# A change to a kernel

A Trainium2 kernel in Tile for eight cores. Each change is traced through the code before it is run; then its result is given, and at the end why.

## The inputs

From the reference program:

~~~python
kernel_name = 'mk_decoder_postln_d1_seqx_r8_07e46f'
~~~

The reference program's inputs, by name, type and shape, before any split over the cores:

~~~text
x: bfloat16 [4, 256, 256]
ctx_1024: bfloat16 [4, 256, 128]
L0_attn_w_qkv: bfloat16 [6144, 256]
L0_attn_w_o: bfloat16 [256, 2048]
L0_xattn_Wq: bfloat16 [128, 128]
L0_xattn_bq: bfloat16 [128]
L0_xattn_Wk: bfloat16 [128, 128]
L0_xattn_bk: bfloat16 [128]
L0_ffn_weight: bfloat16 [256, 256]
L0_ffn_gate_w: bfloat16 [8, 256]
L0_ffn_A_w: bfloat16 [8, 16, 256]
L0_ffn_B_w: bfloat16 [8, 256, 16]
~~~

## The kernel

This version passes the check below. Lines that stand in the diff are not repeated here, as marked.

~~~python
import functools
import numpy as np
import ml_dtypes
import concourse.bass as bass
from concourse import mybir
from concourse.masks import make_identity
from concourse.libnrt import (
    PhysicalAddress,
    get_dma_mask_from_physical,
    logical_to_physical_core_id,
    TRN2_NUM_CORES_PER_NODE,
)
from concourse.kernels.custom_comms.operand import DstId, remote_transfer
BF = mybir.dt.bfloat16
F = mybir.dt.float32
AF = mybir.ActivationFunctionType
ALU = mybir.AluOpType
AX = mybir.AxisListType
NODE = TRN2_NUM_CORES_PER_NODE
EPS = 1e-5
NEG = -1e30
HEADS = 4
CHIP = [list(range(8))]
@functools.cache
def phys_of(node_id):
    return [logical_to_physical_core_id(lg, node_id, trn_type="TRN2") for lg in range(NODE)]
def pick(mask, n, taken=0):
    free = [e for e in range(16) if (mask & ~taken) >> e & 1][:n]
    assert len(free) == n, (hex(mask), hex(taken), n)
    return sum(1 << e for e in free)
def input_shard_spec():
    return {
        "x": ("core_a", None, None),
        "ctx_1024": (("core_a", "core_b"), None, None),
        "L0_attn_w_o": (None, ("core_b", "hbm")),
    }
# ... lines 37 to 51 stand in the diff
    w = ins["L0_attn_w_qkv"]
    x = ins["x"][:, :, :].flatten_outer_dims()
# ... lines 54 to 65 stand in the diff
    ):
        def tp(name="tp"):
# ... lines 68 to 326 stand in the diff
                me = lg % 4
# ... lines 328 to 353 stand in the diff
            f2 = mm("f2")
            for t in range(2):
# ... lines 356 to 388 stand in the diff
                gs[:, 1:2],
                gw[:].rearrange("p (e o) -> p e o", o=1).broadcast_to([128, 8, 16]),
                ALU.mult,
                ALU.mult,
# ... lines 393 to 411 stand in the diff
                me = lg % 8
                pd = tab[lg - me]
                pa = PhysicalAddress.from_phys(pd)
                m = pick(get_dma_mask_from_physical(psrc, pd), n_fin)
# ... lines 416 to 426 stand in the diff
                if me == 0:
                    cc.wait_inc(s2, 8 * n_fin, acquire=[every[:]])
        SP.dma_start(out[0:512].rearrange("(r p) d -> p r d", p=128), every[:, 0:4])
        ACT.dma_start(out[512:1024].rearrange("(r p) d -> p r d", p=128), every[:, 4:8])
~~~

## The check

Each version is built for the chip and then run in the instruction-level simulator with its race detector on. The run must end, and the outputs must be finite and agree with the reference within bounds. A version can fail by a data race, a semaphore race, a deadlock, NaN or inf, wrong values, a read of memory that it has not written, or a refusal by the build. The simulator fills memory that was never written with NaN and refuses most reads of bytes that still belong to an earlier tile. Tile gives a tile its slot at its first write; tiles of one tag take their slots in the order in which the code first writes them, while other ready work may be reordered; a deadlock over slots is found when the kernel is built.

## Change 1, to the kernel above

~~~diff
--- before.py
+++ after.py
@@ -37,15 +37,14 @@
 def rope_tables():
     inv = (1.0 / 10000.0 ** (np.arange(0, 128, 2, dtype=np.float32) / 128)).astype(np.float32)
     ang = np.arange(256, dtype=np.float32)[None, :] * np.concatenate([inv, inv])[:, None]
-    sgn = np.where(np.arange(128) < 64, -1.0, 1.0).astype(np.float32)[:, None]
-    return np.cos(ang), np.sin(ang) * sgn
+    return np.concatenate([np.cos(ang), np.sin(ang)], axis=1).astype(ml_dtypes.bfloat16)
 def mask_tables():
     i = np.arange(128)[:, None]
     c = np.arange(128)[None, :]
     ok0 = (c <= i) & (c > i - 64)
     ok1 = ok0 | ((i < 64) & (c > 64 + i))
     z = np.float32(0.0)
-    return np.where(ok0, z, np.float32(NEG)), np.where(ok1, z, np.float32(NEG))
+    return np.concatenate([np.where(o, z, np.float32(NEG)) for o in (ok0, ok1)], axis=1).astype(ml_dtypes.bfloat16)
 def kernel(tc, ins, outs):
     nc = tc.nc
     PE, ACT, DVE, POOL, SP = nc.tensor, nc.scalar, nc.vector, nc.gpsimd, nc.sync
@@ -54,12 +53,6 @@
     wo = ins["L0_attn_w_o"][:, :]
     ctx = ins["ctx_1024"][:, :, :].flatten_outer_dims()
     out = outs[0][:, :, :].flatten_outer_dims()
-    cos, sin = rope_tables()
-    m0, m1 = mask_tables()
-    rope_np = np.concatenate([cos, sin], axis=1).astype(ml_dtypes.bfloat16)
-    mask_np = np.concatenate([m0, m1, m0, m1], axis=1).astype(ml_dtypes.bfloat16)
-    eye = np.eye(256, dtype=np.float32).reshape(2, 128, 256).transpose(1, 0, 2)
-    cen_np = np.stack([eye - 1.0 / 256, eye - 2.0 / 256], axis=1).reshape(128, 1024).astype(ml_dtypes.bfloat16)
     with (
         tc.tile_pool(name="sb", bufs=1) as sb,
         tc.tile_pool(name="ps", bufs=1, space=bass.MemoryType.PSUM) as ps,
@@ -68,259 +61,243 @@
             return ps.tile([128, 1024], BF, name=name, tag="tp", bufs=2)
         def mm(name="mm"):
             return ps.tile([128, 512], F, name=name, tag="mm", bufs=6)
-        ACT.preload_act_table_set("natural_log_exp_and_others")
-        idn = sb.tile([128, 128], BF, name="idn")
+        def S(name, shape, dt=BF):
+            return sb.tile(shape, dt, name=name)
+        def warm(n):
+            acc = mm("warm")
+            for _ in range(n):
+                PE.matmul(acc[:], hot[:, 0:128], hot[:], start=True, stop=True)
+        hot = S("hot", [128, 512])
+        DVE.memset(hot[:], 0.0)
+        idn = S("idn", [128, 128])
         make_identity(nc, idn[:])
-        every = sb.tile([128, 8, 256], BF, name="every")
-        POOL.memset(every[:], 0.0)
-        xn = sb.tile([128, 4, 256], BF, name="xn")
+        xn = S("xn", [128, 4, 256])
         SP.dma_start(xn[:], x.rearrange("(t p) d -> p t d", p=128))
         pid = SP.partition_id()
         j = pid % 4
-        wn = sb.tile([128, 12, 256], BF, name="wn")
+        wn = S("wn", [128, 12, 256])
         for i in range(3):
             SP.dma_start(
                 wn[:, 4 * i : 4 * i + 4, :],
                 w[bass.ds(j * 512 + 2048 * i, 512), :].rearrange("(t p) d -> p t d", p=128),
             )
-        xo = sb.tile([128, 256], BF, name="xo")
+        xo = S("xo", [128, 256])
         SP.dma_start(xo[:], x[bass.ds(j * 128, 128), :])
-        ctxn = sb.tile([128, 2, 128], BF, name="ctxn")
+        won = S("won", [128, 2, 512])
+        SP.dma_start(won[:], wo.rearrange("(t p) i -> p t i", p=128))
+        ctxn = S("ctxn", [128, 2, 128])
         ACT.dma_start(ctxn[:], ctx.rearrange("(t p) d -> p t d", p=128))
-        wqk = sb.tile([128, 2, 128], BF, name="wqk")
+        wqk = S("wqk", [128, 2, 128])
         ACT.dma_start(wqk[:, 0, :], ins["L0_xattn_Wq"][:, :])
         ACT.dma_start(wqk[:, 1, :], ins["L0_xattn_Wk"][:, :])
-        bqk = sb.tile([128, 2], BF, name="bqk")
+        bqk = S("bqk", [128, 2])
         ACT.dma_start(bqk[:, 0:1], ins["L0_xattn_bq"][:].rearrange("(p o) -> p o", o=1))
         ACT.dma_start(bqk[:, 1:2], ins["L0_xattn_bk"][:].rearrange("(p o) -> p o", o=1))
-        rope = sb.tile([128, 2, 256], BF, name="rope")
-        POOL.dma_start(rope[:], nc.inline_tensor(rope_np, name="rope_tab")[:, :].rearrange("p (a n) -> p a n", a=2))
-        mask = sb.tile([128, 512], BF, name="mask")
-        POOL.dma_start(mask[:], nc.inline_tensor(mask_np, name="mask_tab")[:, :])
-        cen = sb.tile([128, 2, 2, 256], BF, name="cen")
-        POOL.dma_start(cen[:], nc.inline_tensor(cen_np, name="cen_tab")[:, :].rearrange("p (a t n) -> p a t n", a=2, t=2))
-        won = sb.tile([128, 2, 512], BF, name="won")
-        POOL.dma_start(won[:], wo.rearrange("(t p) i -> p t i", p=128))
-        fwn = sb.tile([128, 2, 256], BF, name="fwn")
+        ACT.preload_act_table_set("natural_log_exp_and_others")
+        rope = S("rope", [128, 2, 256])
+        POOL.dma_start(rope[:], nc.inline_tensor(rope_tables(), name="rope_tab")[:, :].rearrange("p (a n) -> p a n", a=2))
+        fwn = S("fwn", [128, 2, 256])
         POOL.dma_start(fwn[:], ins["L0_ffn_weight"][:, :].rearrange("(t p) h -> p t h", p=128))
-        an = sb.tile([128, 256], BF, name="an")
+        mask = S("mask", [128, 256])
+        POOL.dma_start(mask[:], nc.inline_tensor(mask_tables(), name="mask_tab")[:, :])
+        an = S("an", [128, 256])
         POOL.dma_start(an[:], ins["L0_ffn_A_w"][:, :, :].flatten_outer_dims())
-        gn = sb.tile([8, 256], BF, name="gn")
+        gn = S("gn", [8, 256])
         POOL.dma_start(gn[:], ins["L0_ffn_gate_w"][:, :])
-        bn = sb.tile([128, 2, 8, 16], BF, name="bn")
+        bn = S("bn", [128, 2, 8, 16])
         for t in range(2):
             POOL.dma_start(bn[:, t], ins["L0_ffn_B_w"][:, t * 128 : t * 128 + 128, :].rearrange("e p r -> p e r"))
+        every = S("every", [128, 8, 256])
+        cen = S("cen", [128, 2, 2, 256])
+        DVE.memset(every[:], 0.0)
         C = cen[:, 0]
         IC = cen[:, 1]
-        xT = sb.tile([128, 2, 512], BF, name="xT")
-        pt = tp()
-        for k in range(2):
-            for t in range(4):
-                PE.transpose(pt[:, (k * 4 + t) * 128 : (k * 4 + t) * 128 + 128], xn[:, t, k * 128 : k * 128 + 128], idn[:])
-        DVE.tensor_copy(xT[:].rearrange("p k n -> p (k n)"), pt[:])
-        wT = sb.tile([128, 2, 1536], BF, name="wT")
-        qk = sb.tile([128, 2, HEADS, 512], BF, name="qk")
-        qs = sb.tile([128, 2, HEADS, 512], BF, name="qs")
-        t1 = sb.tile([128, 2, HEADS, 512], BF, name="t1")
-        t2 = sb.tile([128, 2, HEADS, 512], BF, name="t2")
-        qr = sb.tile([128, 2, HEADS, 512], BF, name="qr")
-        v = sb.tile([128, 4, 512], BF, name="v")
+        DVE.memset(cen[:, 0], -1.0 / 256)
+        DVE.memset(cen[:, 1], -2.0 / 256)
+        for a in range(2):
+            for t in range(2):
+                DVE.tensor_scalar(cen[:, a, t, t * 128 : t * 128 + 128], idn[:], -(a + 1.0) / 256, None, ALU.add)
+        xT = S("xT", [128, 2, 512])
+        wT = S("wT", [128, 3, 2, 512])
+        qk = S("qk", [128, 2, 2, 2, 512])
+        tt1 = S("tt1", [128, 2, 2, 2, 1024])
+        qr = S("qr", [128, 2, 2, 2, 512])
+        v = S("v", [128, 4, 512])
+        vm = S("vm", [128, 2, 512])
+        woT = S("woT", [128, HEADS, 256])
+        yp = S("yp", [128, 4, 2, 128])
+        zr = S("zr", [128, 4, 2, 128])
+        fin = S("fin", [128, 256])
+        oT = S("oT", [128, HEADS, 512])
+        nmax = S("nmax", [128, 4, 4], F)
+        ssum = S("ssum", [128, 4, 4], F)
+        srec = S("srec", [128, 4, 4], F)
+        pe_ = S("pexp", [128, 4, 4, 128])
+        pn = S("pnrm", [128, 4, 4, 128])
+        pT = S("pT", [128, 4, 4, 128])
         def transpose_w(i):
             pt = tp()
             for k in range(2):
                 for t in range(4):
-                    PE.transpose(
-                        pt[:, (k * 4 + t) * 128 : (k * 4 + t) * 128 + 128],
-                        wn[:, 4 * i + t, k * 128 : k * 128 + 128],
-                        idn[:],
-                    )
-            DVE.tensor_copy(wT[:, :, i * 512 : i * 512 + 512], pt[:].rearrange("p (k n) -> p k n", k=2))
-        def project_qk(i):
-            for h in range(HEADS):
+                    if i == 2:
+                        dst = pt[:, (k * 4 + t) * 128 : (k * 4 + t) * 128 + 128]
+                    else:
+                        g = (k * 2 + t // 2) * 256
+                        dst = pt[:, g : g + 256].rearrange("p (a h f) -> p h a f", h=2, a=2)[:, t % 2]
+                    PE.transpose(dst, wn[:, 4 * i + t, k * 128 : k * 128 + 128], idn[:])
+            DVE.tensor_copy(wT[:, i].rearrange("p k n -> p (k n)"), pt[:])
+        def project(i, hp):
+            for a in range(2):
                 acc = mm()
                 for k in range(2):
-                    PE.matmul(
-                        acc[:],
-                        wT[:, k, i * 512 + h * 128 : i * 512 + h * 128 + 128],
-                        xT[:, k, :],
-                        start=k == 0,
-                        stop=k == 1,
-                    )
-                ACT.activation(qk[:, i, h, :], acc[:], AF.Copy, scale=(128.0**-0.5 if i == 0 else 1.0))
-                if h % 2 == 1:
-                    hh = slice(h - 1, h + 1)
-                    SP.dma_start(qs[0:64, i, hh, :], qk[64:128, i, hh, :])
-                    SP.dma_start(qs[64:128, i, hh, :], qk[0:64, i, hh, :])
+                    o = hp * 256 + a * 128
+                    PE.matmul(acc[:], wT[:, i, k, o : o + 128], xT[:, k, :], start=k == 0, stop=k == 1)
+                ACT.activation(qk[:, i, hp, a, :], acc[:], AF.Copy, scale=(128.0**-0.5 if i == 0 else 1.0))
         def rotate(i, hp):
-            hh = slice(2 * hp, 2 * hp + 2)
-            vw = lambda a: a[:, i, hh, :].rearrange("p h (b n) -> p (h b) n", b=2)
-            tab = lambda a: rope[:, a : a + 1, :].broadcast_to([128, 4, 256])
-            DVE.tensor_tensor(vw(t1), vw(qk), tab(0), ALU.mult)
-            DVE.tensor_tensor(vw(t2), vw(qs), tab(1), ALU.mult)
-            DVE.tensor_tensor(vw(qr), vw(t1), vw(t2), ALU.add)
-        transpose_w(0)
-        project_qk(0)
-        transpose_w(1)
-        project_qk(1)
-        transpose_w(2)
-        for t in range(4):
-            acc = mm()
-            for k in range(2):
-                PE.matmul(acc[:], xT[:, k, t * 128 : t * 128 + 128], wT[:, k, 1024:1536], start=k == 0, stop=k == 1)
-            ACT.copy(v[:, t, :], acc[:])
-        vm = sb.tile([128, 2, 512], BF, name="vm")
-        vv = v[:].rearrange("p (b t) n -> p b t n", t=2)
-        SP.dma_start(vm[0:64], vv[0:64, :, 1, :])
-        SP.dma_start(vm[64:128], vv[64:128, :, 0, :])
-        woT = sb.tile([128, HEADS, 256], BF, name="woT")
-        pt = tp()
-        for h in range(HEADS):
-            for t in range(2):
-                PE.transpose(pt[:, h * 256 + t * 128 : h * 256 + t * 128 + 128], won[:, t, h * 128 : h * 128 + 128], idn[:])
-        DVE.tensor_copy(woT[:].rearrange("p h n -> p (h n)"), pt[:])
-        ctxT = sb.tile([128, 256], BF, name="ctxT")
-        wqkT = sb.tile([128, 256], BF, name="wqkT")
-        pt = tp()
-        for t in range(2):
-            PE.transpose(pt[:, t * 128 : t * 128 + 128], ctxn[:, t, :], idn[:])
-            PE.transpose(pt[:, 256 + t * 128 : 256 + t * 128 + 128], wqk[:, t, :], idn[:])
-        DVE.tensor_copy(ctxT[:], pt[:, 0:256])
-        DVE.tensor_copy(wqkT[:], pt[:, 256:512])
-        bqkf = sb.tile([128, 2], F, name="bqkf")
-        POOL.tensor_copy(bqkf[:], bqk[:])
-        acc = mm()
-        cq = sb.tile([128, 2, 256], BF, name="cq")
-        for t in range(2):
-            PE.matmul(acc[:, t * 256 : t * 256 + 256], wqkT[:, t * 128 : t * 128 + 128], ctxT[:], start=True, stop=True)
-            ACT.activation(cq[:, t, :], acc[:, t * 256 : t * 256 + 256], AF.Identity, bias=bqkf[:, t : t + 1])
-        acc = mm()
-        for t in range(2):
-            PE.matmul(acc[:, t * 256 : t * 256 + 256], cq[:, 0, t * 128 : t * 128 + 128], cq[:, 1, :], start=True, stop=True)
-        cmax = sb.tile([128, 2], F, name="cmax")
-        DVE.tensor_reduce(cmax[:], acc[:].rearrange("p (t n) -> p t n", t=2), AX.X, ALU.max, negate=True)
-        cexp = sb.tile([128, 2, 256], BF, name="cexp")
-        csum = sb.tile([128, 2], F, name="csum")
-        for t in range(2):
-            ACT.activation(cexp[:, t, :], acc[:, t * 256 : t * 256 + 256], AF.Exp, bias=cmax[:, t : t + 1], accum_out=csum[:, t : t + 1])
-        crec = sb.tile([128, 2], F, name="crec")
-        DVE.reciprocal(crec[:], csum[:])
-        catt = sb.tile([128, 2, 256], BF, name="catt")
-        for t in range(2):
-            DVE.scalar_tensor_tensor(catt[:, t, :], cexp[:, t, :], crec[:, t : t + 1], IC[:, t, :], ALU.mult, ALU.add)
-        acc = mm()
-        mT = sb.tile([128, 2, 256], BF, name="mT")
-        for o in range(2):
-            for t in range(2):
-                PE.matmul(acc[:, o * 256 : o * 256 + 256], C[:, t, o * 128 : o * 128 + 128], catt[:, t, :], start=t == 0, stop=t == 1)
-        ACT.copy(mT[:].rearrange("p t n -> p (t n)"), acc[:])
-        ffn = sb.tile([128, 2, 392], BF, name="ffn")
-        acc = mm()
-        for o in range(2):
-            dst = acc[:, o * 256 : o * 256 + 256]
-            for t in range(2):
-                PE.matmul(dst, fwn[:, t, o * 128 : o * 128 + 128], C[:, t, :], start=t == 0, stop=False)
-            PE.matmul(dst, idn[:], C[:, o, :], start=False, stop=True)
-        ACT.copy(ffn[:, :, 0:256], acc[:].rearrange("p (t n) -> p t n", t=2))
-        pt = tp()
-        for o in range(2):
-            PE.transpose(pt[:, o * 136 : o * 136 + 128], an[:, o * 128 : o * 128 + 128], idn[:])
-            PE.transpose(pt[:, o * 136 + 128 : o * 136 + 136], gn[:, o * 128 : o * 128 + 128], idn[0:8, 0:8])
-        DVE.tensor_copy(ffn[:, :, 256:392], pt[:, 0:272].rearrange("p (t n) -> p t n", t=2))
-        acc = mm()
-        for t in range(2):
-            PE.matmul(acc[:, 0:256], bn[:, t].rearrange("p e r -> p (e r)"), C[:, t, :], start=t == 0, stop=t == 1)
-        lb = sb.tile([128, 256], BF, name="lb")
-        ACT.activation(lb[:], acc[:, 0:256], AF.Copy, scale=16.0)
-        bigU = sb.tile([128, 2, 512], BF, name="bigU")
-        bigF = sb.tile([128, 2, 392], BF, name="bigF")
-        POOL.tensor_copy(bigU[:, :, 256:512], C)
-        acc = mm()
-        for o in range(2):
-            for t in range(2):
-                PE.matmul(acc[:, o * 256 : o * 256 + 256], mT[:, t, o * 128 : o * 128 + 128], C[:, t, :], start=t == 0, stop=t == 1)
-        ACT.copy(bigU[:, :, 0:256], acc[:].rearrange("p (t n) -> p t n", t=2))
-        for o in range(2):
-            acc = mm()
-            for t in range(2):
-                PE.matmul(acc[:, 0:392], mT[:, t, o * 128 : o * 128 + 128], ffn[:, t, :], start=t == 0, stop=t == 1)
-            ACT.copy(bigF[:, o, :], acc[:, 0:392])
-        yp = sb.tile([128, 4, 2, 128], BF, name="yp")
-        zr = sb.tile([128, 4, 2, 128], BF, name="zr")
-        fin = sb.tile([128, 256], BF, name="fin")
-        oT = sb.tile([128, HEADS, 512], BF, name="oT")
-        nmax = sb.tile([128, 2, 8], F, name="nmax")
-        ssum = sb.tile([128, 2, 8], F, name="ssum")
-        srec = sb.tile([128, 2, 8], F, name="srec")
-        pe_ = sb.tile([128, 2, 8, 128], BF, name="pexp")
-        pn = sb.tile([128, 2, 8, 128], BF, name="pnrm")
-        pT = sb.tile([128, 2, 8, 128], BF, name="pT")
-        with tc.collective(replica_groups=CHIP, shared_outs=[zr[:], every[:]], sems=2) as cc:
-            s1, s2 = cc.sems
-            for i in range(2):
-                rotate(i, 0)
-            for i in range(2):
-                rotate(i, 1)
+            src = qk[:, i, hp].rearrange("p a (b n) -> p (a b) n", b=2)
+            dst = tt1[:, i, hp].rearrange("p s (g n) -> p s g n", n=256)
+            for s in range(2):
+                DVE.tensor_tensor(dst[:, s], src, rope[:, s : s + 1, :].broadcast_to([128, 4, 256]), ALU.mult)
+            t = tt1[:, i, hp].rearrange("p s (a n) -> p s a n", a=2)
+            POOL.tensor_tensor(qr[:, i, hp, 0], t[:, 0, 0], t[:, 1, 1], ALU.subtract)
+            DVE.tensor_tensor(qr[:, i, hp, 1], t[:, 0, 1], t[:, 1, 0], ALU.add)
+        def project_v():
+            for t in range(4):
+                acc = mm()
+                for k in range(2):
+                    PE.matmul(acc[:], xT[:, k, t * 128 : t * 128 + 128], wT[:, 2, k, :], start=k == 0, stop=k == 1)
+                ACT.copy(v[:, t, :], acc[:])
+            vv = v[:].rearrange("p (b t) n -> p b t n", t=2)
+            SP.dma_start(vm[0:64], vv[0:64, :, 1, :])
+            SP.dma_start(vm[64:128], vv[64:128, :, 0, :])
+        def transpose_wo():
+            pt = tp()
+            for h in range(HEADS):
+                for t in range(2):
+                    PE.transpose(pt[:, h * 256 + t * 128 : h * 256 + t * 128 + 128], won[:, t, h * 128 : h * 128 + 128], idn[:])
+            DVE.tensor_copy(woT[:].rearrange("p h n -> p (h n)"), pt[:])
+        ctxT = S("ctxT", [128, 512])
+        bqkf = S("bqkf", [128, 2], F)
+        cq = S("cq", [128, 2, 256])
+        cmax = S("cmax", [128, 2], F)
+        csum = S("csum", [128, 2], F)
+        crec = S("crec", [128, 2], F)
+        cexp = S("cexp", [128, 2, 256])
+        catt = S("catt", [128, 2, 256])
+        mT = S("mT", [128, 2, 256])
+        ffn = S("ffn", [128, 2, 392])
+        lb = S("lb", [128, 256])
+        bigU = S("bigU", [128, 2, 512])
+        bigF = S("bigF", [128, 2, 392])
+        def ctx_transpose():
+            pt = tp()
+            for t in range(2):
+                PE.transpose(pt[:, t * 128 : t * 128 + 128], ctxn[:, t, :], idn[:])
+                PE.transpose(pt[:, 256 + t * 128 : 256 + t * 128 + 128], wqk[:, t, :], idn[:])
+            DVE.tensor_copy(ctxT[:], pt[:, 0:512])
+            DVE.tensor_copy(bqkf[:], bqk[:])
+        def ctx_project():
+            acc = mm()
+            for t in range(2):
+                PE.matmul(acc[:, t * 256 : t * 256 + 256], ctxT[:, 256 + t * 128 : 384 + t * 128], ctxT[:, 0:256], start=True, stop=True)
+                ACT.activation(cq[:, t, :], acc[:, t * 256 : t * 256 + 256], AF.Identity, bias=bqkf[:, t : t + 1])
+        def ctx_softmax():
+            acc = mm()
+            for t in range(2):
+                PE.matmul(acc[:, t * 256 : t * 256 + 256], cq[:, 0, t * 128 : t * 128 + 128], cq[:, 1, :], start=True, stop=True)
+            DVE.tensor_reduce(cmax[:], acc[:].rearrange("p (t n) -> p t n", t=2), AX.X, ALU.max, negate=True)
+            for t in range(2):
+                ACT.activation(cexp[:, t, :], acc[:, t * 256 : t * 256 + 256], AF.Exp, bias=cmax[:, t : t + 1], accum_out=csum[:, t : t + 1])
+            DVE.reciprocal(crec[:], csum[:])
+            for t in range(2):
+                DVE.scalar_tensor_tensor(catt[:, t, :], cexp[:, t, :], crec[:, t : t + 1], IC[:, t, :], ALU.mult, ALU.add)
+        def ctx_map():
+            acc = mm()
+            for o in range(2):
+                for t in range(2):
+                    PE.matmul(acc[:, o * 256 : o * 256 + 256], C[:, t, o * 128 : o * 128 + 128], catt[:, t, :], start=t == 0, stop=t == 1)
+            ACT.copy(mT[:].rearrange("p t n -> p (t n)"), acc[:])
+        def ffn_mats():
+            acc = mm()
+            for o in range(2):
+                dst = acc[:, o * 256 : o * 256 + 256]
+                for t in range(2):
+                    PE.matmul(dst, fwn[:, t, o * 128 : o * 128 + 128], C[:, t, :], start=t == 0, stop=False)
+                PE.matmul(dst, idn[:], C[:, o, :], start=False, stop=True)
+            ACT.copy(ffn[:, :, 0:256], acc[:].rearrange("p (t n) -> p t n", t=2))
+            pt = tp()
+            for o in range(2):
+                PE.transpose(pt[:, o * 136 : o * 136 + 128], an[:, o * 128 : o * 128 + 128], idn[:])
+                PE.transpose(pt[:, o * 136 + 128 : o * 136 + 136], gn[:, o * 128 : o * 128 + 128], idn[0:8, 0:8])
+            DVE.tensor_copy(ffn[:, :, 256:392], pt[:, 0:272].rearrange("p (t n) -> p t n", t=2))
+        def lora_mats():
+            acc = mm()
+            for t in range(2):
+                PE.matmul(acc[:, 0:256], bn[:, t].rearrange("p e r -> p (e r)"), C[:, t, :], start=t == 0, stop=t == 1)
+            ACT.activation(lb[:], acc[:, 0:256], AF.Copy, scale=16.0)
+        def big_mats():
+            acc = mm()
+            for o in range(2):
+                for t in range(2):
+                    PE.matmul(acc[:, o * 256 : o * 256 + 256], mT[:, t, o * 128 : o * 128 + 128], C[:, t, :], start=t == 0, stop=t == 1)
+            ACT.copy(bigU[:, :, 0:256], acc[:].rearrange("p (t n) -> p t n", t=2))
+            for o in range(2):
+                acc = mm()
+                for t in range(2):
+                    PE.matmul(acc[:, 0:392], mT[:, t, o * 128 : o * 128 + 128], ffn[:, t, :], start=t == 0, stop=t == 1)
+                if o == 0:
+                    DVE.tensor_copy(bigF[:, o, :], acc[:, 0:392])
+                else:
+                    ACT.copy(bigF[:, o, :], acc[:, 0:392])
+        def scores(hp):
+            accs = [mm("S"), mm("S")]
+            m2 = mask[:].rearrange("p (o n) -> p o n", o=1).broadcast_to([128, 2, 256])
+            for hl in range(2):
+                PE.matmul(accs[hl][:], idn[:], m2, start=True, stop=False, skip_group_check=True)
+            g = dict(start=False, stop=True, skip_group_check=True)
             for b in range(2):
-                for hp in range(2):
-                    acc = mm("S")
-                    PE.matmul(acc[:], idn[:], mask[:], start=True, stop=False, skip_group_check=True)
-                    for hl in range(2):
-                        h = 2 * hp + hl
-                        q = qr[:, 0, h, b * 256 : b * 256 + 256]
-                        kk = qr[:, 1, h, b * 256 : b * 256 + 256]
-                        s0 = hl * 256
-                        g = dict(start=False, stop=True, skip_group_check=True)
-                        PE.matmul(acc[:, s0 : s0 + 128], q[:, 0:128], kk[:, 0:128], **g)
-                        s0 += 128
-                        PE.matmul(acc[:, s0 : s0 + 64], q[:, 128:256], kk[:, 128:192], **g)
-                        PE.matmul(acc[0:64, s0 + 64 : s0 + 128], q[:, 128:192], kk[:, 64:128], **g)
-                        PE.matmul(acc[64:128, s0 + 64 : s0 + 128], q[:, 192:256], kk[:, 192:256], **g)
-                    sl = slice(4 * hp, 4 * hp + 4)
-                    DVE.tensor_reduce(nmax[:, b, sl], acc[:].rearrange("p (t n) -> p t n", t=4), AX.X, ALU.max, negate=True)
-                    for t in range(4):
-                        i = 4 * hp + t
-                        ACT.activation(
-                            pe_[:, b, i, :],
-                            acc[:, t * 128 : t * 128 + 128],
-                            AF.Exp,
-                            bias=nmax[:, b, i : i + 1],
-                            accum_out=ssum[:, b, i : i + 1],
-                        )
-                    DVE.reciprocal(srec[:, b, sl], ssum[:, b, sl])
-                    for t in range(4):
-                        i = 4 * hp + t
-                        DVE.tensor_scalar(pn[:, b, i, :], pe_[:, b, i, :], srec[:, b, i : i + 1], None, ALU.mult)
-                pt = tp("pT")
-                for i in range(8):
-                    PE.transpose(pt[:, i * 128 : i * 128 + 128], pn[:, b, i, :], idn[:])
-                DVE.tensor_copy(pT[:, b].rearrange("p t n -> p (t n)"), pt[:])
-                for hp in range(2):
-                    acc = mm("O")
-                    for hl in range(2):
-                        h = 2 * hp + hl
-                        hs = slice(h * 128, h * 128 + 128)
-                        o0 = hl * 256
-                        pa, pb = pT[:, b, 2 * h, :], pT[:, b, 2 * h + 1, :]
-                        va, vb = v[:, 2 * b, hs], v[:, 2 * b + 1, hs]
-                        PE.matmul(acc[:, o0 : o0 + 128], va, pa, start=True, stop=True)
-                        PE.matmul(acc[:, o0 + 128 : o0 + 192], vm[:, b, hs], pb[:, 0:64], start=True, stop=True)
-                        PE.matmul(acc[:, o0 + 192 : o0 + 256], vb, pb[:, 64:128], start=True, stop=True)
-                    ACT.copy(oT[:, 2 * hp : 2 * hp + 2, b * 256 : b * 256 + 256], acc[:].rearrange("p (h n) -> p h n", h=2))
-                acc = mm("Y")
-                for t in range(2):
-                    for h in range(HEADS):
-                        PE.matmul(
-                            acc[:, t * 256 : t * 256 + 256],
-                            woT[:, h, t * 128 : t * 128 + 128],
-                            oT[:, h, b * 256 : b * 256 + 256],
-                            start=h == 0,
-                            stop=h == HEADS - 1,
-                        )
-                DVE.tensor_copy(
-                    yp[:, 2 * b : 2 * b + 2].rearrange("p c t n -> p t c n"),
-                    acc[:].rearrange("p (t c n) -> p t c n", t=2, c=2),
+                for o, qa, qn, ka, kn, c in ((0, 0, 128, 0, 128, 0), (0, 128, 128, 128, 64, 128), (0, 128, 64, 64, 64, 192), (64, 192, 64, 192, 64, 192)):
+                    for a in range(2):
+                        for hl in range(2):
+                            P = slice(hl * 64, hl * 64 + 64)
+                            q = qr[P, 0, hp, a, b * 256 + qa : b * 256 + qa + qn]
+                            kk = qr[P, 1, hp, a, b * 256 + ka : b * 256 + ka + kn]
+                            PE.matmul(accs[hl][o : o + qn, b * 256 + c : b * 256 + c + kn], q, kk, **g)
+            return accs
+        def softmax(u, acc):
+            DVE.tensor_reduce(nmax[:, u], acc[:].rearrange("p (t n) -> p t n", t=4), AX.X, ALU.max, negate=True)
+            for t in range(4):
+                ACT.activation(
+                    pe_[:, u, t, :], acc[:, t * 128 : t * 128 + 128], AF.Exp, bias=nmax[:, u, t : t + 1], accum_out=ssum[:, u, t : t + 1]
                 )
-            n_eng = 4
+        def normalize(u):
+            DVE.reciprocal(srec[:, u], ssum[:, u])
+            for t in range(4):
+                DVE.tensor_scalar(pn[:, u, t, :], pe_[:, u, t, :], srec[:, u, t : t + 1], None, ALU.mult)
+            pt = tp("pT")
+            for t in range(4):
+                PE.transpose(pt[:, t * 128 : t * 128 + 128], pn[:, u, t, :], idn[:])
+            DVE.tensor_copy(pT[:, u].rearrange("p t n -> p (t n)"), pt[:, 0:512])
+        def apply_v(h):
+            acc = mm("O")
+            hs = slice(h * 128, h * 128 + 128)
+            for b in range(2):
+                o0 = b * 256
+                pa, pb = pT[:, h, 2 * b, :], pT[:, h, 2 * b + 1, :]
+                va, vb = v[:, 2 * b, hs], v[:, 2 * b + 1, hs]
+                PE.matmul(acc[:, o0 : o0 + 128], va, pa, start=True, stop=True)
+                PE.matmul(acc[:, o0 + 128 : o0 + 192], vm[:, b, hs], pb[:, 0:64], start=True, stop=True)
+                PE.matmul(acc[:, o0 + 192 : o0 + 256], vb, pb[:, 64:128], start=True, stop=True)
+            ACT.copy(oT[:, h, :], acc[:])
+        yacc = []
+        def output_y(h):
+            if h == 0:
+                yacc.extend([mm("Y"), mm("Y")])
+            for t in range(2):
+                PE.matmul(yacc[t][:], woT[:, h, t * 128 : t * 128 + 128], oT[:, h, :], start=h == 0, stop=h == HEADS - 1)
+        def send_y(cc, sem):
+            DVE.tensor_copy(yp[:, :, 0, :], yacc[0][:].rearrange("p (c n) -> p c n", c=4))
+            ACT.copy(yp[:, :, 1, :], yacc[1][:].rearrange("p (c n) -> p c n", c=4))
             for arm in tc.SwitchCoreId([mybir.EngineType.Pool], n=4 * NODE):
                 lg, psrc = arm.logical % NODE, arm.pa.phys
                 tab = phys_of(arm.node_id_4 & 1)
@@ -328,26 +305,73 @@
                 taken, tr = 0, []
                 for i in range(4):
                     pd = tab[lg - me + i]
-                    m = pick(get_dma_mask_from_physical(psrc, pd), n_eng, taken)
+                    m = pick(get_dma_mask_from_physical(psrc, pd), 4, taken)
                     taken |= m
                     pa = PhysicalAddress.from_phys(pd)
                     tr.append(
                         remote_transfer(
-                            dst_ids=[DstId(rid=pa.rid, pnc=pa.pnc)],
-                            dma_engine_mask=m,
-                            remote_sem=s1.sem,
-                            src=yp[:, i],
-                            dst=zr[:, me],
+                            dst_ids=[DstId(rid=pa.rid, pnc=pa.pnc)], dma_engine_mask=m, remote_sem=sem.sem, src=yp[:, i], dst=zr[:, me]
                         )
                     )
                 cc.remote_dma_fused(tr)
-            cc.wait_inc(s1, 4 * n_eng, acquire=[zr[:]])
+        warm(5)
+        pt = tp()
+        for k in range(2):
+            for t in range(4):
+                PE.transpose(pt[:, (k * 4 + t) * 128 : (k * 4 + t) * 128 + 128], xn[:, t, k * 128 : k * 128 + 128], idn[:])
+        DVE.tensor_copy(xT[:].rearrange("p k n -> p (k n)"), pt[:])
+        ctx_transpose()
+        ctx_project()
+        transpose_w(0)
+        ctx_softmax()
+        project(0, 0)
+        transpose_w(1)
+        project(1, 0)
+        rotate(0, 0)
+        rotate(1, 0)
+        project(0, 1)
+        project(1, 1)
+        transpose_w(2)
+        with tc.collective(replica_groups=CHIP, shared_outs=[zr[:], every[:]], sems=2) as cc:
+            s1, s2 = cc.sems
+            a0, a1 = scores(0)
+            softmax(0, a0)
+            rotate(0, 1)
+            project_v()
+            softmax(1, a1)
+            normalize(0)
+            rotate(1, 1)
+            transpose_wo()
+            normalize(1)
+            a2, a3 = scores(1)
+            apply_v(0)
+            softmax(2, a2)
+            apply_v(1)
+            softmax(3, a3)
+            normalize(2)
+            output_y(0)
+            output_y(1)
+            ctx_map()
+            apply_v(2)
+            normalize(3)
+            output_y(2)
+            apply_v(3)
+            output_y(3)
+            send_y(cc, s1)
+            ffn_mats()
+            POOL.tensor_scalar(bigU[:, :, 256:512], C, EPS**0.5, None, ALU.mult)
+            lora_mats()
+            big_mats()
             zps = mm("z")
+            PE.matmul(zps[:, 0:256], hot[:, 0:128], hot[:, 0:256], start=True, stop=False, skip_group_check=True)
+            for t in range(2):
+                PE.matmul(zps[:, t * 128 : t * 128 + 128], xo[:, t * 128 : t * 128 + 128], idn[:], start=False, stop=False, skip_group_check=True)
+            epsq = S("epsq", [128, 1], F)
+            DVE.memset(epsq[:], EPS * EPS)
+            cc.wait_inc(s1, 16, acquire=[zr[:]])
             for p in range(4):
-                PE.matmul(zps[:, 0:256], idn[:], zr[:, p].rearrange("p t n -> p (t n)"), start=p == 0, stop=False, skip_group_check=True)
-            for t in range(2):
-                PE.matmul(zps[:, t * 128 : t * 128 + 128], xo[:, t * 128 : t * 128 + 128], idn[:], start=False, stop=True, skip_group_check=True)
-            zT = sb.tile([128, 2, 128], BF, name="zT")
+                PE.matmul(zps[:, 0:256], idn[:], zr[:, p].rearrange("p t n -> p (t n)"), start=False, stop=p == 3, skip_group_check=True)
+            zT = S("zT", [128, 2, 128])
             ACT.copy(zT[:, 0, :], zps[:, 0:128])
             DVE.tensor_copy(zT[:, 1, :], zps[:, 128:256])
             f1 = mm("f1")
@@ -356,33 +380,28 @@
                 PE.matmul(f1[:], zT[:, t, :], bigU[:, t, :], start=t == 0, stop=t == 1)
             for t in range(2):
                 PE.matmul(f2[:, 0:392], zT[:, t, :], bigF[:, t, :], start=t == 0, stop=False, skip_group_check=True)
-            junk = sb.tile([128, 256], BF, name="junk")
-            su = sb.tile([128, 8], F, name="su")
-            ACT.activation(junk[:], f1[:, 0:256], AF.Square, accum_out=su[:, 0:1])
-            st = sb.tile([128, 6], F, name="st")
-            ag = sb.tile([128, 2], F, name="ag")
-            DVE.bn_stats(st[:], f1[:, 256:512])
-            DVE.bn_aggr(ag[:], st[:])
+            junk = S("junk", [128, 512])
+            su = S("su", [128, 8], F)
+            ACT.activation(junk[:], f1[:], AF.Square, accum_out=su[:, 0:1])
             gt = f2[:, 384:392]
-            mx = sb.tile([128, 8], F, name="mx")
+            mx = S("mx", [128, 8], F)
             DVE.max(mx[:], gt)
-            gm = sb.tile([128, 8], F, name="gm")
+            gm = S("gm", [128, 8], F)
             DVE.tensor_scalar(gm[:], gt, mx[:, 0:1], None, ALU.subtract)
-            msk = sb.tile([128, 8], F, name="msk")
+            msk = S("msk", [128, 8], F)
             DVE.tensor_scalar(msk[:], gt, mx[:, 1:2], None, ALU.is_ge)
-            e1 = sb.tile([128, 1], F, name="e1")
-            DVE.tensor_scalar(e1[:], ag[:, 1:2], EPS, EPS, ALU.add, ALU.mult)
-            v2 = sb.tile([128, 4], F, name="v2")
-            DVE.scalar_tensor_tensor(v2[:, 0:1], su[:, 0:1], 1.0 / 256, e1[:], ALU.mult, ALU.add)
-            ACT.activation(v2[:, 1:2], v2[:, 0:1], AF.Ln)
+            v2 = S("v2", [128, 4], F)
+            ACT.activation(v2[:, 1:2], su[:, 0:1], AF.Ln, scale=1.0 / 256, bias=epsq[:])
             ACT.activation(v2[:, 2:3], v2[:, 1:2], AF.Exp, scale=-0.5)
-            ge = sb.tile([128, 8], F, name="ge")
+            ge = S("ge", [128, 8], F)
             ACT.activation(ge[:], gm[:], AF.Exp, scale=v2[:, 2:3])
-            gw = sb.tile([128, 8], F, name="gw")
-            gs = sb.tile([128, 2], F, name="gs")
+            e2 = S("e2", [128, 1], F)
+            DVE.tensor_scalar(e2[:], su[:, 0:1], EPS / 256, EPS**3, ALU.mult, ALU.add)
+            gw = S("gw", [128, 8], F)
+            gs = S("gs", [128, 2], F)
             DVE.scalar_tensor_tensor(gw[:], ge[:], 1.0, msk[:], ALU.mult, ALU.mult, accum_out=gs[:, 0:1])
             DVE.reciprocal(gs[:, 1:2], gs[:, 0:1])
-            tt = sb.tile([128, 8, 16], BF, name="tt")
+            tt = S("tt", [128, 8, 16])
             DVE.scalar_tensor_tensor(
                 tt[:],
                 f2[:, 256:384].rearrange("p (e r) -> p e r", e=8),
@@ -393,19 +412,16 @@
             )
             pt = tp("tT")
             PE.transpose(pt[:, 0:128], tt[:].rearrange("p e r -> p (e r)"), idn[:])
-            tT = sb.tile([128, 128], BF, name="tT")
+            tT = S("tT", [128, 128])
             DVE.tensor_copy(tT[:], pt[:, 0:128])
             PE.matmul(f2[:, 0:256], tT[:], lb[:], start=False, stop=True, skip_group_check=True)
-            ACT.activation(junk[:], f2[:, 0:256], AF.Square, accum_out=su[:, 1:2])
-            e2 = sb.tile([128, 1], F, name="e2")
-            DVE.tensor_scalar(e2[:], v2[:, 0:1], EPS, None, ALU.mult)
-            v3 = sb.tile([128, 4], F, name="v3")
-            DVE.scalar_tensor_tensor(v3[:, 0:1], su[:, 1:2], 1.0 / 256, e2[:], ALU.mult, ALU.add)
-            ACT.activation(v3[:, 1:2], v3[:, 0:1], AF.Ln)
+            ACT.activation(junk[:, 0:256], f2[:, 0:256], AF.Square, accum_out=su[:, 1:2])
+            v3 = S("v3", [128, 4], F)
+            ACT.activation(v3[:, 1:2], su[:, 1:2], AF.Ln, scale=1.0 / 256, bias=e2[:])
             ACT.activation(v3[:, 2:3], v3[:, 1:2], AF.Exp, scale=-0.5)
             ACT.activation(fin[:, 0:128], f2[:, 0:128], AF.Copy, scale=v3[:, 2:3])
             DVE.tensor_scalar(fin[:, 128:256], f2[:, 128:256], v3[:, 2:3], None, ALU.mult)
-            n_fin = 4
+            n_fin = 8
             for arm in tc.SwitchCoreId([mybir.EngineType.Pool], n=4 * NODE):
                 lg, psrc = arm.logical % NODE, arm.pa.phys
                 tab = phys_of(arm.node_id_4 & 1)
@@ -416,11 +432,7 @@
                 cc.remote_dma_fused(
                     [
                         remote_transfer(
-                            dst_ids=[DstId(rid=pa.rid, pnc=pa.pnc)],
-                            dma_engine_mask=m,
-                            remote_sem=s2.sem,
-                            src=fin[:],
-                            dst=every[:, me],
+                            dst_ids=[DstId(rid=pa.rid, pnc=pa.pnc)], dma_engine_mask=m, remote_sem=s2.sem, src=fin[:], dst=every[:, me]
                         )
                     ]
                 )
~~~

### Trace

1. Hunks in order.
 - `rope_tables` drops the sign and returns [128,512] bf16. `mask_tables` returns [128,256].
 - The host `cen_np`/`eye` constants go; `cen` is built on DVE.
 - Prologue: `hot`, moved loads, and `every` cleared by DVE.
 - The q and k weights of `L0_attn_w_qkv` are permuted, the `qs` swap DMAs are removed, and `tt1` is new.
 - Scores are split by head, with K=64 on partition halves. Softmax, V and Y run per head; Y uses two banks of tag "mm".
 - The context/FFN maps become functions called in a new order.
 - Exchange one keeps 4 engines, with wait value 16. `zps` starts with a zero matmul.
 - The variance is folded into `bigU`, `epsq` and `e2`. `n_fin` goes from 4 to 8.

2. Rope and weight permutation. For i=0, t=1, k=0, g=0; `"p (a h f) -> p h a f"` indexed `[:, 1]` gives columns a*128+64+f. Head 1 therefore has its low half at 64..127 and its high half at 192..255. t=2 and t=3 use g=256, and k=1 with t=3 uses g=768, ending at 1024, which is the tile's width. `project` with o=hp*256+a*128 yields partitions h*64+f for half a. The angle on partition p uses `inv` twice over 64, so frequency f serves both heads. Runs of 64 bf16 starting on 4-byte boundaries are the case in which, by the Trainium skill's PSUM page, a 2-byte transpose puts each element at its own address.

3. Does `rotate` give the same sign as before? Old low half: x0*cos + x1*(-sin); old high half: x1*cos + x0*sin. New: `t[:, 0, 0]` minus `t[:, 1, 1]` is x0cos − x1sin, and `t[:, 0, 1]` plus `t[:, 1, 0]` is x1cos + x0sin. tt1[i,hp] is [2,1024], seen as s, 4, 256, then s, 2, 512; g=(a b), so the split is consistent. POOL reads and writes SBUF only. The signs agree.

4. `cen`. −1/256 and −2/256 are exact in bf16, and the diagonals 255/256 and 254/256 fit in eight significant bits. For t=1 the diagonal block is columns 128..255 of row block 1. Both memsets and `idn` precede the adds through tracked tiles. The values equal the old table's.

5. Scores, hl=1, b=1, last tuple (64,192,64,192,64,192): q at columns 448..511, k at 448..511, output partitions 64..127, columns 448..511. The old code had q 192:256, k 192:256, and the same corner. The third tuple gives q 128..191 with k 64..127 on partitions 0..63, also as before. Summing a=0 and a=1 restores K=128. The mask repeats per b with step 0 over 2×256, filling 512 columns.

6. Can the two row tiles collide in PSUM? The skill's PSUM page says different row tiles may not access one bank at once. Here hl=0 (rows 0..63) writes only `accs[0]` and hl=1 (rows 64..127) only `accs[1]`; these are two live mm tiles, hence two banks. The remaining pair is the full 128-row mask matmul followed by a 64-row one in the same bank. They share array rows, and the TensorE page has matmuls start and complete in program order. The measured collision is between tiles of one tiling mode. No failure follows from the printed lines, though this is the tightest spot in the matmul code.

7. has_written. The mask uses start=True over [128,512], so the whole bank's bits are set and every later write adds. For `zps`, `hot` is zero, so the start matmul writes 0 on columns 0..255; the `xo` and `zr` matmuls add. Both Y groups accumulate from h=0 to h=3, each in its own bank, with no other start in either.

8. Softmax and V. Score column block t = 2b+tile, and `apply_v` reads `pT[:, h, 2*b]` and `2*b+1`. For tile 1, the first 64 queries use `vm`: rows 0..63 from V tile 2b+1, rows 64..127 from tile 2b. This matches keys 128..191 and 64..127. `oT[:, h, :]` is ordered b*256. In `send_y`, `yp[:, c, t]` takes token block c from `yacc[t]`, equal to the old 2b+c.

9. Slots. tp is 2 banks and mm is 6, so 8 in all. mm first-write order: warm 1, ctx 2-3, project 4-11, S 12-13, v 14-17, S 18-19, O 20-21, Y 22-23, ctx_map 24, O 25-26, ffn 27, lora 28, big 29-31, z 32, f1 33, f2 34. Tile n waits at worst for n−6: 14 for 8; 19 for 13, read by `softmax(1, a1)` earlier in the code; 24 for 18, freed by `softmax(2, a2)`; 28 and 29 for Y 22 and 23, freed by `send_y`. 33 and 34 wait for 27 and 28, both copied out. Every wait points backwards. tp tiles are each copied out right after their transposes. `warm` has no reader and releases after its matmuls.

10. LayerNorm algebra. f1 is [u, sqrt(EPS)*c], so su/256 = mean(u²)+EPS*var, and `epsq` adds EPS². The old sum was su/256 + (var+EPS)*EPS, which is identical. `e2` = su*EPS/256 + EPS³ equals EPS times the old v2. Rounding sqrt(EPS)*C to bf16 only perturbs an epsilon term. `junk` widened to 512 holds the whole f1. `epsq` and `e2` are [128,1] fp32 written by DVE before ACT reads them.

11. Context. `ctxT[:, 256 + t*128 : 384 + t*128]` is the old `wqkT` slice and `0:256` the old `ctxT`. `catt` is ready before `ctx_map`, and `mT` before `big_mats`. `ffn` and `lb` are written before use. No name loses its writer.

12. Semaphores. s1: four senders on 4 engines each is 16, as `wait_inc(s1, 16` states. s2: eight senders on 8 engines is 64, and the kept line reads `8 * n_fin`. `pick(..., n_fin)` must find eight engines towards core 0. The mask contents are not printed; exchange one finds 16 distinct engines across four targets, which suggests wide masks but does not prove them for the other die. `every` is still cleared before the collective opens, and `zr` is wholly written by four senders.

13. Space. The largest new tile is tt1 at 16 KiB per partition, qk and qr are 8 KiB each, and the old qs, t1 and t2 are gone. The total stays far under the limit.

14. Weighing. No value error, unwritten read or slot cycle was found. The riskiest new access is the pair of K=64 row tiles, closed by `accs[hl]` giving each its own bank. Residual doubts are the builder's view of 3-D matmul/transpose operands and the eight-engine pick. The forecast is a pass.

Verdict before the run: it passes the check (chance of passing: 76 in 100).

### Result

The version passed the check.

## Why change 1 passed

A near version failed with a data race:

~~~text
concourse.bass_interp.WorkerRaceCondition: Worker process crashed during simulation: 1 (exit code 1)
Worker 1 raised bass_rust.RaceCondition: Multi-core race on every_141: prior op issued by core 0, current op issued by core 5 (detected on core 0)
WRITE(every_141) without proper synchronization with prior op WRITE(every_141) which is core 0 Pool instruction #15, but this WRITE is only synchronized with core 0 Pool instructions through #4.
Prior Instruction I-500 :  PL Memset wait:S[DMAHOSTGEN0_88]>=16 out=[dt.bfloat16@every_141_set:[[2048, 128], [1, 2048]]] mode=Const constant=0  update:S[Pool_88]++1 layer=timed_kernel
[cut]
~~~

From that version to this one:

~~~diff
--- before.py
+++ after.py
@@ -110,4 +110,5 @@
         every = S("every", [128, 8, 256])
         cen = S("cen", [128, 2, 2, 256])
+        DVE.memset(every[:], 0.0)
         C = cen[:, 0]
         IC = cen[:, 1]
@@ -355,5 +356,4 @@
             normalize(3)
             output_y(2)
-            POOL.memset(every[:], 0.0)
             apply_v(3)
             output_y(3)
@@ -364,6 +364,7 @@
             big_mats()
             zps = mm("z")
-            for t in range(2):
-                PE.matmul(zps[:, t * 128 : t * 128 + 128], xo[:, t * 128 : t * 128 + 128], idn[:], start=True, stop=False, skip_group_check=True)
+            PE.matmul(zps[:, 0:256], hot[:, 0:128], hot[:, 0:256], start=True, stop=False, skip_group_check=True)
+            for t in range(2):
+                PE.matmul(zps[:, t * 128 : t * 128 + 128], xo[:, t * 128 : t * 128 + 128], idn[:], start=False, stop=False, skip_group_check=True)
             epsq = S("epsq", [128, 1], F)
             DVE.memset(epsq[:], EPS * EPS)
~~~

The version holds because the accesses that the change rearranges keep the order they need, and the outputs stay within the bounds; the easiest to break is the clear of `every`. Final sends go only to core 0, so on other cores the clear supplies what the output DMAs read. On core 0 it must precede every peer's write to `every[:, me]`.

Here `DVE.memset(every[:], 0.0)` stands in the prologue, before `with tc.collective(replica_groups=CHIP, shared_outs=[zr[:], every[:]], sems=2) as cc:`. The near version put `POOL.memset(every[:], 0.0)` inside that block, before `apply_v(3)`. Its message names the pair: core 0's memset, Pool instruction #15, and a write by core 5 synchronized with core 0's Pool only through #4. A dependency on core 0 alone does not order a peer's write; the peer must be synchronized with core 0 after the clear. Likely the opening of the collective over its `shared_outs` is what peers synchronize with; the printed code does not show that mechanism. Exchange one gives no such order for core 5, since `me = lg % 4` with targets `tab[lg - me + i]` keeps it among cores 4 to 7. The earlier kernel also cleared on Pool, but before the collective opened, and that placement protected it.

The `zps` hunk plays no part in the message. In the scores each row half writes its own `accs[hl]`, and this run reported no fault there.

The trace in hindsight. The forecast was right. Step 12 holds the deciding fact, "`every` is still cleared before the collective opens", but gives it half a sentence and no reason; step 14 ranks the K=64 row tiles as the riskiest access instead. 

Recounted: mm tiles run 1 to 34, tt1 is 16 KiB, s1 reaches 16 and s2 reaches 64. The mask contents behind `pick(..., n_fin)` are not printed; the pass settles the doubt that eight engines can be found, and that the builder takes the multi-dimensional matmul and transpose operands. Step 6 on the mask matmul beside the 64-row matmuls is settled for the simulator only; no run on a chip is shown.

To carry over. When the clear of a buffer that peers write remotely is moved, check that it stands before the collective that shares the buffer opens, and that each writing core, including those outside an earlier exchange's group, is ordered after it.
